# A change to a kernel

A Trainium2 kernel in raw Bass. Each change is traced through the code before it is run; then its result is given, and at the end why.

## The inputs

The reference program's inputs, by name, type and shape:

~~~text
x: float32 [8, 2048, 128]
adj: int32 [2048, 2048]
L0_gnn_W: float32 [128, 128]
L0_gnn_a: float32 [256, 1]
L0_gnn_node_weights: float32 [2048]
L0_gnn_node_bias: float32 [2048]
L0_gnn_ln_gamma: float32 [128]
L0_gnn_ln_beta: float32 [128]
L1_gnn_W_q: float32 [128, 128]
L1_gnn_W_k: float32 [128, 128]
L1_gnn_W_v: float32 [128, 128]
L1_gnn_W_o: float32 [128, 128]
L1_gnn_b_o: float32 [128]
L2_gnn_W_self: float32 [128, 128]
L2_gnn_b_self: float32 [128]
L2_gnn_W_neigh: float32 [128, 128]
L2_gnn_b_neigh: float32 [128]
L3_gnn_W: float32 [128, 128]
L3_gnn_a: float32 [256, 1]
~~~

## The kernel

This version passes the check below. Parts that the changes do not touch are left out, as marked.

~~~python
from contextlib import ExitStack
import concourse.bass as bass
from concourse import mybir
ALU = mybir.AluOpType
ACT = mybir.ActivationFunctionType
AX = mybir.AxisListType
F32 = mybir.dt.float32
F16 = mybir.dt.float16
BF16 = mybir.dt.bfloat16
I32 = mybir.dt.int32
P = 128
B = 8
N = 2048
F = 128
T = N // P
HEADS = 4
HD = F // HEADS
BANK = 512
CH = N // BANK
LN_EPS = 1e-5
SLOPE = 0.2
MASKED = 1.0e30
SHIFT_UNIT = 1024.0
class Scope:
# ... lines 25 to 27 left out
    def sb(self, name, shape, dtype=F32):
        return self.stack.enter_context(self.nc.sbuf_tensor(f"{self.name}_{name}", shape, dtype))
    def ps(self, name, shape, dtype=F32):
        return self.stack.enter_context(self.nc.psum_tensor(f"{self.name}_{name}", shape, dtype))
    def sem(self, name):
        sem = self.nc.alloc_semaphore(name=f"{self.name}_{name}")
        self.used_sems.append(sem)
        return sem
# ... lines 36 to 41 left out
def node_tiles(dram, b):
    return dram[bass.ds(b, 1)].rearrange("one (p t) f -> p (one t f)", p=P)
def flat(buf):
    return buf.rearrange("p t f -> p (t f)")
def norm_stats(nc, dve, st, tmp, done, base):
    mean2, diff, ssq, var = (tmp[:, k, :] for k in range(4))
    nc.vector.tensor_tensor(mean2, st[:, :, 1], st[:, :, 4], ALU.add).then_inc(done, 1)
    nc.vector.tensor_tensor(diff, st[:, :, 1], st[:, :, 4], ALU.subtract).then_inc(done, 1)
    nc.vector.tensor_tensor(ssq, st[:, :, 2], st[:, :, 5], ALU.add).then_inc(done, 1)
    dve.wait_ge(done, base + 2)
    nc.vector.scalar_tensor_tensor(out=diff, in0=diff, scalar=0.25, in1=diff,
                                   op0=ALU.mult, op1=ALU.mult).then_inc(done, 1)
    dve.wait_ge(done, base + 3)
    nc.vector.tensor_scalar(ssq, ssq, 1.0 / F, LN_EPS, ALU.mult, ALU.add).then_inc(done, 1)
    dve.wait_ge(done, base + 5)
    nc.vector.tensor_tensor(var, ssq, diff, ALU.add).then_inc(done, 1)
def norm_shift(nc, dve, tmp, rstd, shift, done, rooted, roots):
    dve.wait_ge(rooted, roots)
    nc.vector.scalar_tensor_tensor(out=shift, in0=tmp[:, 0, :], scalar=-0.5, in1=rstd,
                                   op0=ALU.mult, op1=ALU.mult).then_inc(done, 1)
def norm_root(nc, pool, tmp, minus_half, rstd, done, value, rooted):
    pool.wait_ge(done, value)
# ... lines 64 to 149 stand in the diff
        @block.gpsimd
        def _(pool):
# ... lines 152 to 339 stand in the diff
        s = Scope(nc, stack, name)
        ext = s.sb("ext", [P, 2 * B])
        ext_col = s.sb("ext_col", [2 * B, 1])
        ext_diag = s.sb("ext_diag", [2 * B, 2 * B])
        ones = s.sb("ones", [2 * B, P])
        ext_all = s.sb("ext_all", [P, 2 * B])
        span = s.sb("span", [P, B])
        low, high = s.sb("low", [P, B]), s.sb("high", [P, B])
        own = s.sb("own", [P, B, T])
        other = s.sb("other", [P, B, T])
        own_e, other_e, value_e = s.sb("own_e", [P, B, T]), s.sb("other_e", [P, B, T]), s.sb("value_e", [P, B, T])
        factor = s.sb("factor", [P, B, T])
        rows = s.sb("rows", [P, P])
        ext_ps = s.ps("ext_ps", [2 * B, P])
        all_ps = s.ps("all_ps", [P, 2 * B])
        rows_ps = s.ps("rows_ps", [P, P])
        ones_ready, ext_done, ext_turned, diag_done, spread = (s.sem("ones_ready"), s.sem("ext_done"), s.sem("ext_turned"),
                                                               s.sem("diag_done"), s.sem("spread"))
        span_done, exponents, factors = s.sem("span_done"), s.sem("exponents"), s.sem("factors")
        rows_turned, rows_kept, rows_stored = s.sem("rows_turned"), s.sem("rows_kept"), s.sem("rows_stored")
        block = s.block()
        s1, s2 = keep["s1"], keep["s2"]
        by_batch = [P, B, T]
        @block.gpsimd
        def _(pool):
            nc.gpsimd.memset(ones[:], 1.0).then_inc(ones_ready, 1)
        @block.vector
        def _(dve):
            nc.vector.tensor_reduce(ext[:, 0:B], s2[:], AX.X, ALU.max).then_inc(ext_done, 1)
            nc.vector.tensor_reduce(ext[:, B:2 * B], s2[:], AX.X, ALU.min, negate=True).then_inc(ext_done, 1)
            dve.wait_ge(ext_turned, 1)
            nc.vector.tensor_reduce(ext_col[:], ext_ps[:], AX.X, ALU.max).then_inc(diag_done, 1)
            dve.wait_ge(diag_done, 1)
            nc.vector.tensor_scalar(ext_diag[:], keep["ident"][0:2 * B, 0:2 * B], ext_col[:, 0:1], None, ALU.mult).then_inc(diag_done, 1)
# ... lines 374 to 376 left out
            top = ext_all[:, 0:B].unsqueeze(2).to_broadcast(by_batch)
            nc.vector.tensor_tensor(span[:], ext_all[:, 0:B], ext_all[:, B:2 * B], ALU.add).then_inc(span_done, 1)
            nc.vector.tensor_tensor(own[:], s1[:], top, ALU.add).then_inc(span_done, 1)
            nc.vector.tensor_tensor(other[:], s2[:], top, ALU.subtract).then_inc(span_done, 1)
            dve.wait_ge(span_done, 3)
            nc.vector.tensor_scalar(low[:], span[:], -CENTRE, None, ALU.mult).then_inc(span_done, 1)
            nc.vector.tensor_scalar(high[:], span[:], HEAD, None, ALU.mult).then_inc(span_done, 1)
            nc.vector.scalar_tensor_tensor(out=own[:], in0=own[:], scalar=0.0, in1=span[:].unsqueeze(2).to_broadcast(by_batch),
                                           op0=ALU.max, op1=ALU.min).then_inc(span_done, 1)
            dve.wait_ge(span_done, 7)
            nc.vector.scalar_tensor_tensor(out=own_e[:], in0=own[:], scalar=1.0 - SLOPE, in1=low[:].unsqueeze(2).to_broadcast(by_batch),
                                           op0=ALU.mult, op1=ALU.add).then_inc(exponents, 1)
            nc.vector.scalar_tensor_tensor(out=other_e[:], in0=other[:], scalar=SLOPE - 1.0,
                                           in1=low[:].unsqueeze(2).to_broadcast(by_batch), op0=ALU.mult, op1=ALU.add).then_inc(exponents, 1)
            nc.vector.tensor_tensor(value_e[:], other[:], high[:].unsqueeze(2).to_broadcast(by_batch), ALU.add).then_inc(exponents, 1)
            if first:
                nc.vector.tensor_scalar(keep["has_deg"][:], keep["rdeg"][:], 0.0, None, ALU.is_gt)
                nc.vector.tensor_scalar(keep["rdeg"][:], keep["rdeg"][:], 1.0, None, ALU.max).then_inc(span_done, 1)
                dve.wait_ge(span_done, 8)
                nc.vector.reciprocal(keep["rdeg"][:], keep["rdeg"][:])
# ... lines 397 to 407 left out
        def _(pe):
            pe.wait_ge(ext_done, 2)
            nc.tensor.transpose(ext_ps[:], ext[:], keep["ident"][:]).then_inc(ext_turned, 1)
            pe.wait_ge(ones_ready, 1)
            pe.wait_ge(diag_done, 2)
            nc.tensor.matmul(all_ps[:], ones[:], ext_diag[:], start=True, stop=True).then_inc(spread, 1)
            pe.wait_ge(factors, 1)
            nc.tensor.transpose(rows_ps[:], factor[:].rearrange("p b t -> p (b t)"), keep["ident"][:]).then_inc(rows_turned, 1)
# ... lines 416 to 420 left out
def gat_attention(nc, io, keep, name, x_in, x_out, residual_elu):
    HALF = N // 2
    IT = HALF // P
    STEPS = 4 * T
    PB = 4
    FIN = (10, 12, 14)
    STAGES = 3 if residual_elu else 1
    with ExitStack() as stack:
# ... lines 429 to 432 left out
        row = s.sb("row", [P, 2, N])
# ... lines 434 to 440 left out
        h_loaded, x_loaded = [s.sem(f"h_loaded{k}") for k in range(2)], [s.sem(f"x_loaded{k}") for k in range(2)]
        row_loaded = [[s.sem(f"row_loaded{k}{half}") for half in range(2)] for k in range(2)]
        w_ready, weighed, drained = s.sem("w_ready"), s.sem("weighed"), s.sem("drained")
        value_kept, h_scaled = s.sem("value_kept"), s.sem("h_scaled")
        rz_done, e_ready, o_ready, r_done = s.sem("rz_done"), s.sem("e_ready"), s.sem("o_ready"), s.sem("r_done")
        o_stored = [s.sem(f"o_stored{half}") for half in range(2)]
        block = s.block()
        def tile(half, it):
            return acc[:, half, it // 3, (it % 3) * (F + 1):(it % 3 + 1) * (F + 1)]
        def half_rows(dram, b, half):
            return node_tiles(dram, b)[:, half * IT * F:(half + 1) * IT * F]
        @block.sync
        def _(sp):
            def load(b, k):
                sp.dma_start(h[:, k], io["h_nodes"][bass.ds(b, 1)].rearrange("one p t f -> p (one t) f")).then_inc(h_loaded[k], 16)
                for half in range(2):
                    cols = slice(half * HALF, (half + 1) * HALF)
                    sp.dma_start(row[:, k, cols], io["u_rows"][bass.ds(b, 1), cols].partition_broadcast(P)).then_inc(row_loaded[k][half], 16)
                sp.dma_start(flat(x[:, k]), node_tiles(x_in, b)).then_inc(x_loaded[k], 16)
            def store(b, half, n):
# ... lines 461 to 464 left out
                sp.dma_start(half_rows(x_out, b, half), flat(o[:])).then_inc(o_stored[half], 16)
            load(0, 0)
            load(1, 1)
            with sp.Fori(0, B // 2) as i:
# ... lines 469 to 473 left out
                with sp.If(i < B // 2 - 1):
                    load(nc.s_assert_within(2 * i + 2, 0, B - 1, skip_runtime_bounds_check_because="only before the last i"), 0)
# ... lines 476 to 480 left out
        def _(dve):
            def stored_before(half, stores):
                dve.wait_ge(o_stored[1 - half], 16 * stores)
            def finish(k, half, n, stores, loads):
# ... lines 485 to 493 left out
                for it in range(IT):
                    add = h[:, k, half * IT + it, 0:F] if residual_elu else x[:, k, half * IT + it, :]
                    last = nc.vector.scalar_tensor_tensor(out=(y if residual_elu else o)[:, it, :], in0=tile(half, it)[:, 0:F],
# ... lines 497 to 516 left out
            with dve.Fori(0, B // 2) as i:
                for g in range(STEPS):
                    k, half, jt = g // (2 * T), g // T % 2, g % T
# ... lines 520 to 537 left out
        def _(act):
            def scale_h(b, k, loads):
# ... lines 540 to 542 left out
                for t in range(T):
                    last = nc.scalar.activation(hv[:, k, t, :], h[:, k, t, :], ACT.Copy, scale=value[:, k, t:t + 1])
# ... lines 545 to 570 left out
        def _(pe):
            pe.sem_inc(weighed, PB)
            with pe.Fori(0, B // 2) as i:
                for g in range(STEPS):
                    k, half, jt = g // (2 * T), g // T % 2, g % T
# ... lines 576 to 580 left out
                    for it in range(IT):
                        mm = nc.tensor.matmul(tile(half, it), w[:, g % PB, it * P:(it + 1) * P], hv[:, k, jt, :],
                                              start=(jt == 0 and it % 3 == 0), stop=(jt == T - 1), skip_group_check=True)
                    mm.then_inc(weighed, 1)
def nodes1(nc, io, keep):
    with ExitStack() as stack:
        s = Scope(nc, stack, "p1")
        x = [s.sb(f"x{k}", [P, T, F]) for k in range(2)]
        hn = s.sb("hn", [P, T, F])
        hT = s.sb("hT", [P, N])
# ... lines 591 to 597 left out
        rstd, shift, minus_half = s.sb("rstd", [P, T]), s.sb("shift", [P, T]), s.sb("minus_half", [P, T])
        tp_ps = s.ps("tp_ps", [P, 2, BANK])
        qk_ps = s.ps("qk_ps", [P, 4, BANK])
        v_ps = s.ps("v_ps", [P, 2, BANK])
        weights_in, consts_ready, x_loaded = s.sem("weights_in"), s.sem("consts_ready"), [s.sem(f"x_loaded{k}") for k in range(2)]
        chain, rooted, normed, turned, hT_kept = s.sem("chain"), s.sem("rooted"), s.sem("normed"), s.sem("turned"), s.sem("hT_kept")
# ... lines 604 to 607 left out
        CHAIN = NORM_STEPS + 1
# ... lines 609 to 619 left out
        def _(sp):
# ... lines 621 to 631 left out
            def first():
                load(0, 0)
                load(1, 1)
                for buf, m in ((wqk[0], "L1_gnn_W_q"), (wqk[1], "L1_gnn_W_k"), (wv, "L1_gnn_W_v")):
                    sp.dma_start(buf[:], io[m][:]).then_inc(weights_in, 16)
            def turn(b, k, i):
                if not last_two(i):
                    sp.wait_ge(normed, CH * (b + 1))
                    load(b + 2, k)
                store(b, k, i)
# ... lines 642 to 653 left out
        def _(dve):
            def stats(b, k, i):
                dve.wait_ge(x_loaded[k], 16 * (i + 1))
                for t in range(T):
                    last = nc.vector.bn_stats(st[:, t, :], x[k][:, t, :])
# ... lines 659 to 664 left out
            def split(b, k, i, q):
# ... lines 666 to 671 left out
                for g in range(2):
                    ins = nc.vector.tensor_copy(v[k][:, g, 4 * q:4 * q + 4, :, 0:HD],
                                                v_ps[:, q % 2, :].rearrange("p (t g a d) -> p g t a d", g=2, a=2, d=HD)[:, g])
                ins.then_inc(v_kept, 1)
            def first():
                stats(0, 0, 0)
                shifts(0)
            def turn(b, k, i, more=True):
                if more:
                    stats(b + 1, 1 - k, i + k)
                dve.wait_ge(stored[k], 80 * i)
                split(b, k, i, 0)
                if more:
                    shifts(b + 1)
                for q in range(1, CH):
                    split(b, k, i, q)
# ... lines 688 to 691 left out
        def _(act):
            def norm(b, k, q):
                if q == 0:
                    act.wait_ge(chain, (b + 1) * CHAIN)
                for t in range(4 * q, 4 * q + 4):
                    last = nc.scalar.activation(hn[:, t, :], x[k][:, t, :], ACT.Relu, bias=shift[:, t:t + 1], scale=rstd[:, t:t + 1])
                last.then_inc(normed, 1)
            def first():
                for q in range(CH):
                    norm(0, 0, q)
            def keep_hT(b, q):
                act.wait_ge(turned, CH * b + q + 1)
                nc.scalar.copy(hT[:, q * BANK:(q + 1) * BANK], tp_ps[:, q % 2, :]).then_inc(hT_kept, 1)
            def turn(b, k, i, more=True):
# ... lines 706 to 721 left out
        def _(pe):
            def turn_nodes(b, q):
                pe.wait_ge(normed, CH * b + q + 1)
                pe.wait_ge(hT_kept, CH * b + q + 1)
                for t in range(4 * q, 4 * q + 4):
                    mm = nc.tensor.transpose(tp_ps[:, q % 2, (t % 4) * P:(t % 4 + 1) * P], hn[:, t, :], keep["ident"][:])
                mm.then_inc(turned, 1)
            def batch(b):
                turn_nodes(b, 0)
                for q in range(CH):
# ... lines 732 to 740 left out
                    for t in range(4 * q, 4 * q + 4):
                        mm = nc.tensor.matmul(v_ps[:, q % 2, (t % 4) * P:(t % 4 + 1) * P], hT[:, t * P:(t + 1) * P], wv[:],
# ... lines 743 to 747 left out
def head_attention(nc, io, keep):
# ... lines 749 to 753 left out
    RT = T // CH
    UNITS = RT * CH
    TURN = UNITS // 4
    SLOTS = UNITS + 1
    PB, LAG = 4, 3
# ... lines 759 to 762 left out
        mbias = s.sb("mbias", [P, T, N], BF16)
# ... lines 764 to 861 left out
                    mm = nc.tensor.transpose(mx_ps[0:2 * RT, buf, 0, 0:P], mrow[:], keep["ident"][:])
# ... lines 863 to 941 left out
            def mask(g, i):
                if g in mine:
                    c, jt = g // T % CH, g % T
                    dve.wait_ge(exp_done, 2 * (BODY * i + g + 1) + SB)
                    nc.vector.tensor_tensor(w[:, g % PB], w[:, g % PB],
                                            keep["mask_t"][:, jt, c * BANK:(c + 1) * BANK].unsqueeze(1).to_broadcast([P, 2, BANK]),
                                            ALU.mult).then_inc(masked_dve, 1)
# ... lines 949 to 994 left out
def nodes2(nc, io, keep):
    GB = 4
# ... lines 997 to 1005 left out
        hn = s.sb("hn", [P, T, F])
        hT = s.sb("hT", [P, N])
        g = s.sb("g", [P, T, 2, F], F16)
        own = s.sb("own", [P, T, F])
# ... lines 1010 to 1012 left out
        bias = s.sb("bias", [P, T, F])
        st = s.sb("st", [P, T, 6])
        tmp = s.sb("tmp", [P, 4, T])
        rstd, shift, minus_half = s.sb("rstd", [P, T]), s.sb("shift", [P, T]), s.sb("minus_half", [P, T])
        ry_ps = s.ps("ry_ps", [P, 2, BANK])
        tp_ps = s.ps("tp_ps", [P, 2, BANK])
        g_ps = s.ps("g_ps", [P, GB, 2, 2 * F])
        weights_in, consts_ready, sel_ready, bias_ready = (s.sem("weights_in"), s.sem("consts_ready"), s.sem("sel_ready"),
                                                           s.sem("bias_ready"))
# ... lines 1022 to 1024 left out
        chain, rooted, normed, turned, hT_kept = s.sem("chain"), s.sem("rooted"), s.sem("normed"), s.sem("turned"), s.sem("hT_kept")
        g_done, hi_done, lo_done, own_done = s.sem("g_done"), s.sem("hi_done"), s.sem("lo_done"), s.sem("own_done")
# ... lines 1027 to 1029 left out
        CHAIN = NORM_STEPS + 1
# ... lines 1031 to 1082 left out
            def first(b):
                pool.wait_ge(x1_loaded, 16 * (b + 1))
                pool.wait_ge(x2_done, CH * b)
                nc.gpsimd.tensor_tensor(x1b[:], x1[:], bo[:].unsqueeze(1).to_broadcast([P, T, F]), ALU.add).then_inc(x1b_done, 1)
# ... lines 1087 to 1147 left out
            def first(b):
                act.wait_ge(chain, (b + 1) * CHAIN)
                act.wait_ge(turned, CH * b)
                for t in range(T):
                    last = nc.scalar.activation(hn[:, t, :], x2[:, t, :], ACT.Relu, bias=shift[:, t:t + 1], scale=rstd[:, t:t + 1])
                last.then_inc(normed, 1)
            def keep_hT(b, q):
                act.wait_ge(turned, CH * b + q + 1)
                nc.scalar.copy(hT[:, q * BANK:(q + 1) * BANK], tp_ps[:, q % 2, :]).then_inc(hT_kept, 1)
# ... lines 1157 to 1182 left out
            def first(b):
                for q in range(CH):
                    pe.wait_ge(divided, CH * b + min(q + 3, CH))
                    pe.wait_ge(x2_done, CH * b + max(q - 1, 0))
                    for t in range(4 * q, 4 * q + 4):
                        mm = nc.tensor.matmul(ry_ps[:, q % 2, (t % 4) * P:(t % 4 + 1) * P], ot[:, t * P:(t + 1) * P], wo[:],
                                              start=True, stop=True)
                    mm.then_inc(y_done, 1)
            def turn_nodes(b, q):
                pe.wait_ge(hT_kept, CH * b + q + 1)
                for t in range(4 * q, 4 * q + 4):
                    mm = nc.tensor.transpose(tp_ps[:, q % 2, (t % 4) * P:(t % 4 + 1) * P], hn[:, t, :], keep["ident"][:])
                mm.then_inc(turned, 1)
# ... lines 1196 to 1216 left out
def neighbours(nc, io, keep):
    SLOTS = 4
# ... lines 1219 to 1221 left out
        own = s.sb("own", [P, 2, T, F])
# ... lines 1223 to 1225 left out
        hn = s.sb("hn", [P, T, F])
        hT = s.sb("hT", [P, N])
# ... lines 1228 to 1233 left out
        rstd, shift, minus_half = s.sb("rstd", [P, T]), s.sb("shift", [P, T]), s.sb("minus_half", [P, T])
        dots = s.sb("dots", [P, T, 2])
        sum_ps = s.ps("sum_ps", [P, SLOTS, BANK])
        tp_ps = s.ps("tp_ps", [P, 2, BANK])
        h_ps = s.ps("h_ps", [P, 2, BANK])
        THREES = [range(t, min(t + 3, T)) for t in range(0, T, 3)]
        TH = len(THREES)
        weights_in, consts_ready, wa_done, w_ready = s.sem("weights_in"), s.sem("consts_ready"), s.sem("wa_done"), s.sem("w_ready")
# ... lines 1242 to 1244 left out
        chain, rooted, normed, turned, hT_kept = s.sem("chain"), s.sem("rooted"), s.sem("normed"), s.sem("turned"), s.sem("hT_kept")
        h_done, h_kept, scores_kept, h_stored = s.sem("h_done"), s.sem("h_kept"), s.sem("scores_kept"), s.sem("h_stored")
        block = s.block()
        CHAIN = NORM_STEPS + 1
# ... lines 1249 to 1285 left out
            def first(b, tiles):
                dve.wait_ge(own_loaded, 16 * (b + 1))
                for t in tiles:
                    dve.wait_ge(summed, T * b + t + 1)
                    nc.vector.scalar_tensor_tensor(out=part[:, t, :], in0=sum_ps[:, t % SLOTS, 0:F], scalar=keep["rdeg"][:, t:t + 1],
                                                   in1=of(own, b)[:, 0, t, :], op0=ALU.mult, op1=ALU.add).then_inc(part_done, 1)
                    dve.wait_ge(part_done, T * b + t + 1)
                    nc.vector.scalar_tensor_tensor(out=part[:, t, :], in0=sum_ps[:, t % SLOTS, F:2 * F], scalar=keep["rdeg"][:, t:t + 1],
                                                   in1=part[:, t, :], op0=ALU.mult, op1=ALU.add).then_inc(used, 1)
# ... lines 1295 to 1321 left out
            def scores(b):
                dve.wait_ge(h_kept, TH * (b + 1))
                for k, m in enumerate(("s1", "s2")):
                    nc.vector.tensor_copy(keep[m][:, bass.ds(b, 1), :], dots[:, :, k:k + 1].rearrange("p t one -> p one t")).then_inc(scores_kept, 1)
# ... lines 1326 to 1359 left out
            def first(b, tiles):
                pe.wait_ge(g_loaded, 16 * (b + 1))
                for it in tiles:
                    pe.wait_ge(used, T * b + it + 1)
                    for jt in range(T):
                        mm = nc.tensor.matmul(sum_ps[:, it % SLOTS, 0:2 * F], keep["mask_t"][:, jt, it * P:(it + 1) * P],
                                              of(g, b)[:, 0, jt, :], start=(jt == 0), stop=(jt == T - 1))
                    mm.then_inc(summed, 1)
            def turn_nodes(b, qs):
                pe.wait_ge(normed, b + 1)
                for q in qs:
                    pe.wait_ge(hT_kept, CH * b + q + 1)
                    for t in range(4 * q, 4 * q + 4):
                        mm = nc.tensor.transpose(tp_ps[:, q % 2, (t % 4) * P:(t % 4 + 1) * P], hn[:, t, :], keep["ident"][:])
                    mm.then_inc(turned, 1)
# ... lines 1375 to 1404 left out
        io[name] = nc.dram_tensor(name, shape, dtype, kind="Internal").ap()
    with ExitStack() as stack:
        s = Scope(nc, stack, "keep")
        keep = {"mask_t": s.sb("mask_t", [P, T, N], BF16), "ident": s.sb("ident", [P, P]),
                "ident16": s.sb("ident16", [P, P], BF16)}
        for name in ("s1", "s2", "u", "v", "s2_08", "s2_02"):
            keep[name] = s.sb(name, [P, B, T])
        keep["rdeg"], keep["has_deg"] = s.sb("rdeg", [P, T]), s.sb("has_deg", [P, T])
# ... lines 1413 to 1437 left out
    arrays, io = {}, {}
    for name, a in laid.items():
        arrays[f"in_{name}"] = a = _np.ascontiguousarray(a)
        io[name] = nc.dram_tensor(f"in_{name}", a.shape, _mybir.dt.from_np(a.dtype), kind="ExternalInput").ap()
# ... lines 1442 to 1445 left out
~~~

## The check

Each version is built for the chip and then run in the instruction-level simulator with its race detector on. The run must end, and the outputs must be finite and agree with the reference within bounds. A version can fail by a data race, a semaphore race, a deadlock, NaN or inf, wrong values, a read of memory that it has not written, or a refusal by the build. The simulator fills memory that was never written with NaN and refuses most reads of bytes that still belong to an earlier tile.

## Change 1, to the kernel above

~~~diff
--- before.py
+++ after.py
@@ -64,86 +64,117 @@
     nc.gpsimd.tensor_tensor(rstd, tmp[:, 3, :], minus_half, ALU.pow).then_inc(rooted, 1)
 NORM_STEPS = 7
 def masks_and_nodes0(nc, io, keep):
+    E = F + 2
+    THREES = [range(t, min(t + 3, T)) for t in range(0, T, 3)]
+    TH = len(THREES)
     with ExitStack() as stack:
         s = Scope(nc, stack, "p0")
         adj_in = s.sb("adj_in", [P, 2, N], I32)
         m01 = s.sb("m01", [P, 2, N], BF16)
-        ones_seen = s.sb("ones_seen", [P, N], BF16)
         mbias = s.sb("mbias", [P, 2, N], BF16)
-        x = s.sb("x", [P, T, F])
+        x = [s.sb(f"x{k}", [P, T, F]) for k in range(2)]
         hn = s.sb("hn", [P, T, F])
         hT = s.sb("hT", [P, N])
-        h0 = s.sb("h0", [P, T, F])
+        h0 = s.sb("h0", [P, T, E])
         h1 = s.sb("h1", [P, T, F])
         h = s.sb("h", [P, T, F + 1])
-        w = s.sb("w", [P, F])
+        w_in, w_mean, w = s.sb("w_in", [P, F]), s.sb("w_mean", [P, 1]), s.sb("w", [P, E])
         gamma = s.sb("gamma", [P, F])
         beta = s.sb("beta", [P, F])
         a12 = s.sb("a12", [P, 2, F])
+        ga = s.sb("ga", [P, 2, F])
+        products = s.sb("products", [P, 2, F])
+        ba = s.sb("ba", [P, 2])
+        ba_sum = s.sb("ba_sum", [P, 1])
         nw = s.sb("nw", [P, T])
         nw1 = s.sb("nw1", [P, T])
         nb = s.sb("nb", [P, T])
+        nb_rows = s.sb("nb_rows", [T, P])
+        nb_spread = s.sb("nb_spread", [T, T, P])
+        ones = s.sb("ones", [T, P])
+        scale = s.sb("scale", [P, T, P])
         st_x, st_h = s.sb("st_x", [P, T, 6]), s.sb("st_h", [P, T, 6])
         tmp_x, tmp_h = s.sb("tmp_x", [P, 4, T]), s.sb("tmp_h", [P, 4, T])
         rstd_x, shift_x = s.sb("rstd_x", [P, T]), s.sb("shift_x", [P, T])
-        rstd_h, shift_h = s.sb("rstd_h", [P, T]), s.sb("shift_h", [P, T])
-        dots = s.sb("dots", [P, 2, T])
-        products = s.sb("products", [P, T, F])
+        rstd_h = s.sb("rstd_h", [P, T])
+        own = s.sb("own", [P, T])
         minus_half = s.sb("minus_half", [P, T])
         mt_ps = s.ps("mt_ps", [P, 2, T, P], BF16)
         tp_ps = s.ps("tp_ps", [P, 2, BANK])
         pj_ps = s.ps("pj_ps", [P, 2, BANK])
-        weights_in, ident_zero, ident_ready = s.sem("weights_in"), s.sem("ident_zero"), s.sem("ident_ready")
-        adj_loaded, x_loaded = [s.sem(f"adj_loaded{k}") for k in range(2)], s.sem("x_loaded")
+        weights_in, consts_ready, ident_ready = s.sem("weights_in"), s.sem("consts_ready"), s.sem("ident_ready")
+        adj_loaded, x_loaded = [s.sem(f"adj_loaded{k}") for k in range(2)], [s.sem(f"x_loaded{k}") for k in range(2)]
         m01_ready, mbias_ready = s.sem("m01_ready"), s.sem("mbias_ready")
         mbias_stored = [s.sem(f"mbias_stored{k}") for k in range(2)]
-        mt_turned, mt_kept, counted = s.sem("mt_turned"), s.sem("mt_kept"), s.sem("counted")
-        nw1_ready = s.sem("nw1_ready")
+        mt_turned, mt_kept = s.sem("mt_turned"), s.sem("mt_kept")
+        nw1_ready, scale_ready, nb_turned, nb_kept, nb_ready = (s.sem("nw1_ready"), s.sem("scale_ready"), s.sem("nb_turned"),
+                                                                s.sem("nb_kept"), s.sem("nb_ready"))
+        prepared, w_ready = s.sem("prepared"), s.sem("w_ready")
         chain_x, rooted_x, chain_h, rooted_h = s.sem("chain_x"), s.sem("rooted_x"), s.sem("chain_h"), s.sem("rooted_h")
-        x_normed, x_scaled, h_turned, hT_kept = s.sem("x_normed"), s.sem("x_scaled"), s.sem("h_turned"), s.sem("hT_kept")
-        projected, h0_kept, h0_normed = s.sem("projected"), s.sem("h0_kept"), s.sem("h0_normed")
-        gamma_done, h_ready, dots_done, h_stored = s.sem("gamma_done"), s.sem("h_ready"), s.sem("dots_done"), s.sem("h_stored")
-        scores_kept = s.sem("scores_kept")
+        x_normed, h_turned, hT_kept = s.sem("x_normed"), s.sem("h_turned"), s.sem("hT_kept")
+        projected, h0_kept, h1_ready = s.sem("projected"), s.sem("h0_kept"), s.sem("h1_ready")
+        gamma_done, h_ready, h_stored = s.sem("gamma_done"), s.sem("h_ready"), s.sem("h_stored")
+        own_done, scores_kept = s.sem("own_done"), s.sem("scores_kept")
         block = s.block()
         CHAIN = NORM_STEPS + 1
+        CHAIN_H = 5
+        def batches(eng, turn):
+            turn(0, 0, 0)
+            with eng.Fori(0, B // 2 - 1) as i:
+                turn(2 * i + 1, 1, i)
+                turn(2 * i + 2, 0, i + 1)
+            turn(B - 1, 1, B // 2 - 1)
+        def last(b):
+            return isinstance(b, int) and b == B - 1
+        def first(b):
+            return isinstance(b, int) and b == 0
         @block.sync
         def _(sp):
-            def load_x(b):
-                sp.dma_start(flat(x[:]), node_tiles(io["x"], b)).then_inc(x_loaded, 16)
+            def load_x(b, k):
+                sp.dma_start(flat(x[k][:]), node_tiles(io["x"], b)).then_inc(x_loaded[k], 16)
             def load_adj(b, k):
                 rows = io["adj"].rearrange("(p t) j -> p t j", t=T)[:, bass.ds(2 * b + k, 1), :]
                 sp.dma_start(adj_in[:, k, :], rows.rearrange("p one j -> p (one j)")).then_inc(adj_loaded[k], 16)
-            def store_mbias(b):
-                for k in range(2):
-                    sp.wait_ge(mbias_ready, 2 * b + k + 1)
-                    sp.dma_start(io["mask_bias"][bass.ds((2 * b + k) * P, P), :], mbias[:, k, :]).then_inc(mbias_stored[k], 16)
+            def store_mbias(b, k):
+                sp.wait_ge(mbias_ready, 2 * b + k + 1)
+                sp.dma_start(io["mask_bias"][bass.ds((2 * b + k) * P, P), :], mbias[:, k, :]).then_inc(mbias_stored[k], 16)
             def store_h(b):
                 sp.wait_ge(h_ready, b + 1)
                 sp.dma_start(io["h_nodes"][bass.ds(b, 1)].rearrange("one p t f -> p (one t f)"), flat(h[:])).then_inc(h_stored, 16)
-            load_x(0)
+            def following(b, k):
+                sp.wait_ge(x_normed, b + 1)
+                load_x(b + 2, k)
+                for a in range(2):
+                    sp.wait_ge(m01_ready, 2 * (b + 1) + a + 1)
+                    load_adj(b + 2, a)
+                    store_mbias(b + 1, a)
+            load_x(0, 0)
+            sp.dma_start(nw[:], io["L0_gnn_node_weights"][:]).then_inc(weights_in, 16)
+            sp.dma_start(nb[:], io["L0_gnn_node_bias"][:]).then_inc(weights_in, 16)
             load_adj(0, 0)
             load_adj(0, 1)
-            sp.dma_start(w[:], io["L0_gnn_W"][:]).then_inc(weights_in, 16)
+            sp.dma_start(w_in[:], io["L0_gnn_W"][:]).then_inc(weights_in, 16)
             sp.dma_start(gamma[:], io["L0_gnn_ln_gamma"][0:1, :].partition_broadcast(P)).then_inc(weights_in, 16)
             sp.dma_start(beta[:], io["L0_gnn_ln_beta"][0:1, :].partition_broadcast(P)).then_inc(weights_in, 16)
             for k in range(2):
                 sp.dma_start(a12[:, k, :], io["L0_gnn_a"][k:k + 1, :].partition_broadcast(P)).then_inc(weights_in, 16)
-            sp.dma_start(nw[:], io["L0_gnn_node_weights"][:]).then_inc(weights_in, 16)
-            sp.dma_start(nb[:], io["L0_gnn_node_bias"][:]).then_inc(weights_in, 16)
-            def following(b):
-                sp.wait_ge(x_normed, b + 1)
-                load_x(b + 1)
-                for k in range(2):
-                    sp.wait_ge(m01_ready, 2 * b + k + 1)
-                    load_adj(b + 1, k)
-                store_mbias(b)
-            following(0)
-            with sp.Fori(0, B - 2) as j:
-                following(j + 1)
-                store_h(j)
-            store_mbias(B - 1)
-            store_h(B - 2)
-            store_h(B - 1)
+            load_x(1, 1)
+            for a in range(2):
+                sp.wait_ge(m01_ready, a + 1)
+                load_adj(1, a)
+                store_mbias(0, a)
+            following(0, 0)
+            with sp.Fori(0, B // 2 - 2) as i:
+                following(2 * i + 1, 1)
+                store_h(2 * i)
+                following(2 * i + 2, 0)
+                store_h(2 * i + 1)
+            following(B - 3, 1)
+            store_h(B - 4)
+            for a in range(2):
+                store_mbias(B - 1, a)
+            for b in range(B - 3, B):
+                store_h(b)
             for k in range(2):
                 sp.wait_ge(mbias_stored[k], 16 * B)
             sp.wait_ge(h_stored, 16 * B)
@@ -152,188 +183,214 @@
             def root_x(b):
                 norm_root(nc, pool, tmp_x, minus_half[:], rstd_x[:], chain_x, b * CHAIN + NORM_STEPS, rooted_x)
             def root_h(b):
-                norm_root(nc, pool, tmp_h, minus_half[:], rstd_h[:], chain_h, b * CHAIN + NORM_STEPS, rooted_h)
-            def affine(b):
-                pool.wait_ge(h0_normed, b + 1)
-                nc.gpsimd.tensor_tensor(h1[:], h1[:], gamma[:].unsqueeze(1).to_broadcast([P, T, F]), ALU.mult).then_inc(gamma_done, 1)
-                pool.wait_ge(gamma_done, b + 1)
-                pool.wait_ge(h_stored, 16 * b)
-                pool.wait_ge(dots_done, 2 * b)
-                nc.gpsimd.tensor_tensor(h[:, :, 0:F], h1[:], beta[:].unsqueeze(1).to_broadcast([P, T, F]),
-                                        ALU.add).then_inc(h_ready, 1)
-            nc.gpsimd.memset(minus_half[:], -0.5).then_inc(ident_zero, 1)
-            nc.gpsimd.memset(keep["ident"][:], 0.0).then_inc(ident_zero, 1)
-            nc.gpsimd.memset(keep["ident16"][:], 0.0).then_inc(ident_zero, 1)
-            nc.gpsimd.memset(h[:, :, F:F + 1], 1.0).then_inc(ident_zero, 1)
-            pool.wait_ge(ident_zero, 4)
+                norm_root(nc, pool, tmp_h, minus_half[:], rstd_h[:], chain_h, (b + 1) * CHAIN_H, rooted_h)
+            def turn(b, k, half):
+                if not last(b):
+                    root_x(b + 1)
+                root_h(b)
+            nc.gpsimd.memset(minus_half[:], -0.5).then_inc(consts_ready, 1)
+            nc.gpsimd.memset(keep["ident"][:], 0.0).then_inc(consts_ready, 1)
+            nc.gpsimd.memset(keep["ident16"][:], 0.0).then_inc(consts_ready, 1)
+            nc.gpsimd.memset(h[:, :, F:F + 1], 1.0).then_inc(consts_ready, 1)
+            nc.gpsimd.memset(ones[:], 1.0).then_inc(consts_ready, 1)
+            pool.wait_ge(consts_ready, 5)
             for m in (keep["ident"], keep["ident16"]):
                 nc.gpsimd.affine_select(out=m[:], in_=m[:], compare_op=ALU.not_equal, fill=1.0, base=0,
                                         pattern=[[-1, P]], channel_multiplier=1).then_inc(ident_ready, 1)
             root_x(0)
-            pool.wait_ge(weights_in, 16 * 7)
-            root_x(1)
-            root_h(0)
-            affine(0)
-            with pool.Fori(0, B - 2) as j:
-                root_x(j + 2)
-                root_h(j + 1)
-                affine(j + 1)
-            root_h(B - 1)
-            affine(B - 1)
+            batches(pool, turn)
         @block.vector
         def _(dve):
-            def masks(b):
-                for k in range(2):
-                    dve.wait_ge(adj_loaded[k], 16 * (b + 1))
-                    dve.wait_ge(mt_turned, 2 * b + k + 1)
-                    dve.wait_ge(counted, 2 * b + k + 1)
-                    nc.vector.tensor_scalar(m01[:, k, :].rearrange("p (t q) -> p t q", q=P),
-                                            adj_in[:, k, :].rearrange("p (q t) -> p t q", t=T), 0, None, ALU.is_gt).then_inc(m01_ready, 1)
-                for k in range(2):
-                    dve.wait_ge(m01_ready, 2 * b + k + 1)
-                    dve.wait_ge(mbias_stored[k], 16 * b)
-                    nc.vector.tensor_scalar(mbias[:, k, :], m01[:, k, :], MASKED, -MASKED,
-                                            ALU.mult, ALU.add).then_inc(mbias_ready, 1)
-            def stats_x(b):
-                dve.wait_ge(x_loaded, 16 * (b + 1))
+            def mask(b, k):
+                dve.wait_ge(adj_loaded[k], 16 * (b + 1))
+                dve.wait_ge(mt_turned, 2 * b + k + 1)
+                nc.vector.tensor_scalar(m01[:, k, :].rearrange("p (t q) -> p t q", q=P),
+                                        adj_in[:, k, :].rearrange("p (q t) -> p t q", t=T), 0, 0.0, ALU.is_gt, ALU.add,
+                                        accum_out=keep["rdeg"][:, bass.ds(2 * b + k, 1)]).then_inc(m01_ready, 1)
+                dve.wait_ge(m01_ready, 2 * b + k + 1)
+                dve.wait_ge(mbias_stored[k], 16 * b)
+                nc.vector.tensor_scalar(mbias[:, k, :], m01[:, k, :], MASKED, -MASKED,
+                                        ALU.mult, ALU.add).then_inc(mbias_ready, 1)
+            def stats_x(b, k, half):
+                dve.wait_ge(x_loaded[k], 16 * (half + 1))
                 for t in range(T):
-                    last = nc.vector.bn_stats(st_x[:, t, :], x[:, t, :])
-                last.then_inc(chain_x, 1)
+                    ins = nc.vector.bn_stats(st_x[:, t, :], x[k][:, t, :])
+                ins.then_inc(chain_x, 1)
                 dve.wait_ge(chain_x, b * CHAIN + 1)
                 norm_stats(nc, dve, st_x, tmp_x, chain_x, b * CHAIN + 1)
             def shift_of_x(b):
                 norm_shift(nc, dve, tmp_x, rstd_x[:], shift_x[:], chain_x, rooted_x, b + 1)
-            def scale_x(b):
-                dve.wait_ge(x_normed, b + 1)
+            def stats_h(b):
+                base = b * CHAIN_H
+                square, ssq, var = tmp_h[:, 0, :], tmp_h[:, 1, :], tmp_h[:, 3, :]
+                dve.wait_ge(h0_kept, TH * (b + 1) + 2)
                 for t in range(T):
-                    ins = nc.vector.tensor_scalar(hn[:, t, :], hn[:, t, :], nw1[:, t:t + 1], nb[:, t:t + 1], ALU.mult, ALU.add)
-                    if t % 4 == 3:
-                        ins.then_inc(x_scaled, 1)
-            def stats_h(b):
-                dve.wait_ge(h0_kept, CH * (b + 1) + 2)
-                for t in range(T):
-                    last = nc.vector.bn_stats(st_h[:, t, :], h0[:, t, :])
-                last.then_inc(chain_h, 1)
-                dve.wait_ge(chain_h, b * CHAIN + 1)
-                norm_stats(nc, dve, st_h, tmp_h, chain_h, b * CHAIN + 1)
-            def norm_h(b):
-                norm_shift(nc, dve, tmp_h, rstd_h[:], shift_h[:], chain_h, rooted_h, b + 1)
-                dve.wait_ge(chain_h, (b + 1) * CHAIN)
-                dve.wait_ge(h_ready, b)
-                for t in range(T):
-                    last = nc.vector.tensor_scalar(h1[:, t, :], h0[:, t, :], rstd_h[:, t:t + 1], shift_h[:, t:t + 1], ALU.mult, ALU.add)
-                last.then_inc(h0_normed, 1)
+                    ins = nc.vector.bn_stats(st_h[:, t, :], h0[:, t, 0:F])
+                ins.then_inc(chain_h, 1)
+                dve.wait_ge(chain_h, base + 1)
+                nc.vector.tensor_tensor(square, st_h[:, :, 1], st_h[:, :, 1], ALU.mult).then_inc(chain_h, 1)
+                nc.vector.tensor_tensor(ssq, st_h[:, :, 2], st_h[:, :, 5], ALU.add).then_inc(chain_h, 1)
+                dve.wait_ge(chain_h, base + 3)
+                nc.vector.tensor_scalar(ssq, ssq, 1.0 / F, LN_EPS, ALU.mult, ALU.add).then_inc(chain_h, 1)
+                dve.wait_ge(chain_h, base + 4)
+                dve.wait_ge(rooted_h, b)
+                nc.vector.tensor_tensor(var, ssq, square, ALU.add).then_inc(chain_h, 1)
             def scores(b):
-                dve.wait_ge(h_ready, b + 1)
-                dve.wait_ge(scores_kept, 2 * b)
+                dve.wait_ge(rooted_h, b + 1)
+                nc.vector.tensor_tensor(own[:], h0[:, :, F], rstd_h[:], ALU.mult).then_inc(own_done, 1)
+                nc.vector.tensor_tensor(keep["s2"][:, bass.ds(b, 1), :].rearrange("p one t -> p (one t)"), h0[:, :, F + 1], rstd_h[:],
+                                        ALU.mult).then_inc(scores_kept, 1)
+                dve.wait_ge(own_done, b + 1)
+                nc.vector.tensor_scalar(keep["s1"][:, bass.ds(b, 1), :].rearrange("p one t -> p (one t)"), own[:], ba_sum[:, 0:1], None,
+                                        ALU.add).then_inc(scores_kept, 1)
+            def affine(b):
+                dve.wait_ge(h1_ready, b + 1)
+                nc.vector.tensor_tensor(h1[:], h1[:], gamma[:].unsqueeze(1).to_broadcast([P, T, F]), ALU.mult).then_inc(gamma_done, 1)
+                dve.wait_ge(gamma_done, b + 1)
+                dve.wait_ge(h_stored, 16 * b)
+                nc.vector.tensor_tensor(h[:, :, 0:F], h1[:], beta[:].unsqueeze(1).to_broadcast([P, T, F]), ALU.add).then_inc(h_ready, 1)
+            def prepare():
+                dve.wait_ge(weights_in, 16 * 7)
+                nc.vector.tensor_reduce(w_mean[:], w_in[:], AX.X, ALU.add).then_inc(prepared, 1)
+                nc.vector.tensor_tensor(ga[:], a12[:], gamma[:].unsqueeze(1).to_broadcast([P, 2, F]), ALU.mult).then_inc(prepared, 1)
                 for k in range(2):
-                    for t in range(T):
-                        last = nc.vector.tensor_tensor_reduce(
-                            out=products[:, t, :], in0=h[:, t, 0:F], in1=a12[:, k, :], scale=1.0, scalar=0.0,
-                            op0=ALU.mult, op1=ALU.add, accum_out=dots[:, k, t:t + 1])
-                    last.then_inc(dots_done, 1)
-                    dve.wait_ge(dots_done, 2 * b + k + 1)
-                nc.vector.tensor_copy(keep["s1"][:, bass.ds(b, 1), :], dots[:, 0:1, :]).then_inc(scores_kept, 1)
-                nc.vector.tensor_copy(keep["s2"][:, bass.ds(b, 1), :], dots[:, 1:2, :]).then_inc(scores_kept, 1)
-            stats_x(0)
-            masks(0)
+                    nc.vector.tensor_tensor_reduce(out=products[:, k, :], in0=a12[:, k, :], in1=beta[:], scale=1.0, scalar=0.0,
+                                                   op0=ALU.mult, op1=ALU.add, accum_out=ba[:, k:k + 1]).then_inc(prepared, 1)
+                dve.wait_ge(prepared, 4)
+                nc.vector.tensor_scalar(w_mean[:], w_mean[:], 1.0 / F, None, ALU.mult).then_inc(prepared, 1)
+                nc.vector.tensor_tensor(ba_sum[:], ba[:, 0:1], ba[:, 1:2], ALU.add).then_inc(prepared, 1)
+                dve.wait_ge(prepared, 6)
+                nc.vector.tensor_scalar(w[:, 0:F], w_in[:], w_mean[:, 0:1], None, ALU.subtract).then_inc(w_ready, 1)
+                dve.wait_ge(w_ready, 1)
+                for k in range(2):
+                    nc.vector.tensor_tensor_reduce(out=products[:, k, :], in0=w[:, 0:F], in1=ga[:, k, :], scale=1.0, scalar=0.0,
+                                                   op0=ALU.mult, op1=ALU.add, accum_out=w[:, F + k:F + k + 1]).then_inc(w_ready, 1)
+                dve.wait_ge(nb_turned, 1)
+                nc.vector.tensor_copy(nb_rows[:], tp_ps[0:T, 0, 0:P]).then_inc(nb_kept, 1)
+                dve.wait_ge(nb_kept, 1)
+                nc.vector.tensor_tensor(nb_spread[:], nb_rows[:].unsqueeze(1).to_broadcast([T, T, P]),
+                                        keep["ident"][0:T, 0:T].unsqueeze(2).to_broadcast([T, T, P]), ALU.mult).then_inc(nb_ready, 1)
+            def turn(b, k, half):
+                if not last(b):
+                    mask(b + 1, 0)
+                    stats_x(b + 1, 1 - k, half + k)
+                stats_h(b)
+                if not last(b):
+                    shift_of_x(b + 1)
+                    mask(b + 1, 1)
+                scores(b)
+                if not first(b):
+                    affine(b - 1)
+            stats_x(0, 0, 0)
+            mask(0, 0)
             shift_of_x(0)
-            dve.wait_ge(weights_in, 16 * 7)
-            nc.vector.tensor_scalar(nw1[:], nw[:], 1.0, None, ALU.add).then_inc(nw1_ready, 1)
-            dve.wait_ge(nw1_ready, 1)
-            scale_x(0)
-            stats_x(1)
-            masks(1)
-            shift_of_x(1)
-            stats_h(0)
-            norm_h(0)
-            scale_x(1)
-            with dve.Fori(0, B - 2) as j:
-                stats_x(j + 2)
-                masks(j + 2)
-                shift_of_x(j + 2)
-                stats_h(j + 1)
-                scores(j)
-                norm_h(j + 1)
-                scale_x(j + 2)
-            stats_h(B - 1)
-            scores(B - 2)
-            norm_h(B - 1)
-            scores(B - 1)
+            prepare()
+            mask(0, 1)
+            batches(dve, turn)
+            affine(B - 1)
         @block.scalar
         def _(act):
-            def keep_masks(b):
-                for k in range(2):
-                    act.wait_ge(m01_ready, 2 * b + k + 1)
-                    act.wait_ge(counted, 2 * b + k + 2)
-                    nc.scalar.activation(ones_seen[:], m01[:, k, :], ACT.Copy,
-                                         accum_out=keep["rdeg"][:, bass.ds(2 * b + k, 1)]).then_inc(counted, 1)
-                    act.wait_ge(mt_turned, 2 * b + k + 3)
-                    nc.scalar.activation(keep["mask_t"][:, :, bass.ds((2 * b + k) * P, P)], mt_ps[:, k], ACT.Copy).then_inc(mt_kept, 1)
-            def norm_x(b):
+            def keep_mask(b, k):
+                act.wait_ge(mt_turned, 2 * b + k + 3)
+                nc.scalar.activation(keep["mask_t"][:, :, bass.ds((2 * b + k) * P, P)], mt_ps[:, k], ACT.Copy).then_inc(mt_kept, 1)
+            def norm_x(b, k):
                 act.wait_ge(chain_x, (b + 1) * CHAIN)
                 act.wait_ge(h_turned, CH * b)
                 for t in range(T):
-                    last = nc.scalar.activation(hn[:, t, :], x[:, t, :], ACT.Relu, bias=shift_x[:, t:t + 1],
-                                                scale=rstd_x[:, t:t + 1])
-                last.then_inc(x_normed, 1)
+                    ins = nc.scalar.activation(hn[:, t, :], x[k][:, t, :], ACT.Relu, bias=shift_x[:, t:t + 1],
+                                               scale=rstd_x[:, t:t + 1])
+                ins.then_inc(x_normed, 1)
             def keep_hT(b, q):
                 act.wait_ge(h_turned, CH * b + q + 1)
                 nc.scalar.copy(hT[:, q * BANK:(q + 1) * BANK], tp_ps[:, q % 2, :]).then_inc(hT_kept, 1)
-            def keep_h0(b):
-                act.wait_ge(h0_normed, b)
+            def keep_h0(b, n):
+                tiles = THREES[n]
+                act.wait_ge(projected, TH * b + n + 1)
+                nc.scalar.copy(h0[:, tiles[0]:tiles[0] + len(tiles), :],
+                               pj_ps[:, n % 2, 0:len(tiles) * E].rearrange("p (t f) -> p t f", f=E)).then_inc(h0_kept, 1)
+            def keep_nodes(b):
+                act.wait_ge(scores_kept, 2 * b)
                 keep_hT(b, 0)
-                for q in range(CH):
-                    if q + 1 < CH:
-                        keep_hT(b, q + 1)
-                    act.wait_ge(projected, CH * b + q + 1)
-                    nc.scalar.copy(h0[:, 4 * q:4 * q + 4, :],
-                                   pj_ps[:, q % 2, :].rearrange("p (t f) -> p t f", f=F)).then_inc(h0_kept, 1)
+                keep_hT(b, 1)
+                keep_h0(b, 0)
+                keep_h0(b, 1)
+                keep_hT(b, 2)
+                keep_h0(b, 2)
+                keep_hT(b, 3)
+                for n in range(3, TH):
+                    keep_h0(b, n)
+            def norm_h(b):
+                act.wait_ge(rooted_h, b + 1)
+                act.wait_ge(h_ready, b)
+                for t in range(T):
+                    ins = nc.scalar.activation(h1[:, t, :], h0[:, t, 0:F], ACT.Copy, scale=rstd_h[:, t:t + 1])
+                ins.then_inc(h1_ready, 1)
+            def turn(b, k, half):
+                keep_nodes(b)
+                keep_mask(b, 0)
+                keep_mask(b, 1)
+                if not last(b):
+                    norm_x(b + 1, 1 - k)
+                norm_h(b)
             act.sem_inc(mt_kept, 2)
             act.sem_inc(hT_kept, 2)
             act.sem_inc(h0_kept, 2)
-            act.sem_inc(counted, 2)
-            norm_x(0)
-            keep_masks(0)
-            with act.Fori(0, B - 1) as j:
-                keep_h0(j)
-                norm_x(j + 1)
-                keep_masks(j + 1)
-            keep_h0(B - 1)
+            act.wait_ge(weights_in, 16 * 7)
+            nc.scalar.activation(nw1[:], nw[:], ACT.Identity, bias=1.0).then_inc(nw1_ready, 1)
+            act.wait_ge(nw1_ready, 1)
+            act.wait_ge(ident_ready, 2)
+            for t in range(T):
+                ins = nc.scalar.activation(scale[:, t, :], keep["ident"][:], ACT.Copy, scale=nw1[:, t:t + 1])
+            ins.then_inc(scale_ready, 1)
+            norm_x(0, 0)
+            batches(act, turn)
         @block.tensor
         def _(pe):
-            def turn_masks(b):
-                for k in range(2):
-                    pe.wait_ge(m01_ready, 2 * b + k + 1)
-                    pe.wait_ge(mt_kept, 2 * b + k + 1)
-                    for t in range(T):
-                        mm = nc.tensor.transpose(mt_ps[:, k, t, :], m01[:, k, t * P:(t + 1) * P], keep["ident16"][:])
-                    mm.then_inc(mt_turned, 1)
+            def turn_mask(b, k):
+                pe.wait_ge(m01_ready, 2 * b + k + 1)
+                pe.wait_ge(mt_kept, 2 * b + k + 1)
+                for t in range(T):
+                    mm = nc.tensor.transpose(mt_ps[:, k, t, :], m01[:, k, t * P:(t + 1) * P], keep["ident16"][:])
+                mm.then_inc(mt_turned, 1)
             def turn_nodes(b, q):
-                pe.wait_ge(x_scaled, CH * b + q + 1)
                 pe.wait_ge(hT_kept, CH * b + q + 1)
+                nc.tensor.matmul(tp_ps[:, q % 2, :], ones[:], nb_spread[:, 4 * q:4 * q + 4, :].rearrange("k t p -> k (t p)"),
+                                 start=True, stop=False, skip_group_check=True)
                 for t in range(4 * q, 4 * q + 4):
-                    mm = nc.tensor.transpose(tp_ps[:, q % 2, (t % 4) * P:(t % 4 + 1) * P], hn[:, t, :], keep["ident"][:])
+                    mm = nc.tensor.matmul(tp_ps[:, q % 2, (t % 4) * P:(t % 4 + 1) * P], hn[:, t, :], scale[:, t, :],
+                                          start=False, stop=True, skip_group_check=True)
                 mm.then_inc(h_turned, 1)
-            def project(b):
+            def project(b, n):
+                pe.wait_ge(hT_kept, CH * b + THREES[n][-1] // 4 + 3)
+                pe.wait_ge(h0_kept, TH * b + n + 1)
+                for k, t in enumerate(THREES[n]):
+                    mm = nc.tensor.matmul(pj_ps[:, n % 2, k * E:(k + 1) * E], hT[:, t * P:(t + 1) * P], w[:], start=True, stop=True)
+                mm.then_inc(projected, 1)
+            def turn(b, k, half):
+                pe.wait_ge(x_normed, b + 1)
                 turn_nodes(b, 0)
-                for q in range(CH):
-                    if q + 1 < CH:
-                        turn_nodes(b, q + 1)
-                    pe.wait_ge(hT_kept, CH * b + q + 3)
-                    pe.wait_ge(h0_kept, CH * b + q + 1)
-                    for t in range(4 * q, 4 * q + 4):
-                        mm = nc.tensor.matmul(pj_ps[:, q % 2, (t % 4) * P:(t % 4 + 1) * P], hT[:, t * P:(t + 1) * P],
-                                              w[:], start=True, stop=True)
-                    mm.then_inc(projected, 1)
+                turn_nodes(b, 1)
+                project(b, 0)
+                project(b, 1)
+                turn_nodes(b, 2)
+                project(b, 2)
+                turn_nodes(b, 3)
+                for n in range(3, TH):
+                    project(b, n)
+                if not last(b):
+                    turn_mask(b + 1, 0)
+                    turn_mask(b + 1, 1)
             pe.sem_inc(mt_turned, 2)
             pe.wait_ge(ident_ready, 2)
             pe.wait_ge(weights_in, 16 * 7)
-            turn_masks(0)
-            with pe.Fori(0, B - 1) as j:
-                project(j)
-                turn_masks(j + 1)
-            project(B - 1)
+            nc.tensor.transpose(tp_ps[0:T, 0, 0:P], nb[:], keep["ident"][:]).then_inc(nb_turned, 1)
+            turn_mask(0, 0)
+            turn_mask(0, 1)
+            pe.wait_ge(consts_ready, 5)
+            pe.wait_ge(scale_ready, 1)
+            pe.wait_ge(w_ready, 3)
+            pe.wait_ge(nb_ready, 1)
+            batches(pe, turn)
 def row_shifts(nc, io, keep, name, first):
     CENTRE, HEAD = 0.65, 0.35
     with ExitStack() as stack:
~~~

### Trace

**Step 1, hunks in order.**
- Declarations: `x` becomes two buffers. `h0` widens to E=130 columns and `w` to [P,130]. `ones_seen`, `dots` and `shift_h` go. `scale`, `nb_spread`, `nb_rows`, `ones`, `ga`, `ba` and `own` arrive. PSUM tensors are unchanged. Semaphores `counted`, `x_scaled`, `dots_done` and `h0_normed` go; `x_loaded` becomes a pair.
- `sp`: loads and stores are rescheduled through `following`.
- `pool`: only `root_x` and `root_h` remain, and `affine` leaves.
- `dve`: masks count degrees by `accum_out`; `prepare`, a short `stats_h`, `scores` and `affine` run here.
- `act`: `keep_mask`, `norm_x`, `keep_nodes`, `norm_h`, `scale`.
- `pe`: bias matmul plus scaled transposes into `tp_ps`, and projection in threes into `pj_ps`.

**Step 2, space.** The large p0 buffers come to about 104 KiB (`adj_in` 16, `x` 16, nine of about 8). The `keep` tensors add about 68 KiB. That is far below the roughly 208 KiB usable. PSUM is 4+2+2 banks, exactly 8.

**Step 3, algebra.** Does the centred weight give the same norm? `w` is `w_in` minus its row mean, so h0 has mean zero over features. The two half means of `bn_stats` are then opposite, and `square` = mean² replaces 0.25·diff². Scores: column F+k is w·(gamma·a_k), times rstd, plus beta·a_k. Both constants go into `s1` through `ba_sum`. The printed lines of `row_shifts` use s1+max(s2), s2−max(s2) and max−min, which do not change under that move. The degree is `accum_out` with `ALU.add` of 0/1 values, into column 2b+k of `rdeg`. The values agree.

**Step 4, PE bias.** `nb_spread[k,t,p]` = nb_rows[k,p]·ident[k,t], so the ones matmul puts nb[p,t] in every row. It has start=True over all 512 columns of one bank; the four following matmuls have start=False and add where the bits are set. The PSUM page of the Trainium skill states exactly that behaviour. In `project` each group is a single matmul with start=True over 3·130=390 columns, so clearing bits harms no open sum.

**Step 5, PSUM handshakes.** `turn_nodes(b,q)` waits `hT_kept` ≥ 4b+q+1 with 2 seeded, so the copy of q−2 is done. `project(b,n)` waits `h0_kept` ≥ 6b+n+1 with 2 seeded; at b=1, n=0 that is 7, meaning five real copies, so n=4 of batch 0 has left bank 0. The early transpose of `nb` into `tp_ps` is read by the vector copy before `nb_ready`, which `pe` awaits. These close.

**Step 6, deadlock at the start.** `prepare` needs `weights_in` 112, and seven loads are issued: nw, nb, w_in, gamma, beta and two of a12. It also needs `nb_turned`, which `pe` gives before `turn_mask(0,0)`. `mask(1,0)` needs `mt_turned` ≥ 3, the seed 2 plus `turn_mask(0,0)`, and `adj_loaded[0]` ≥ 32, issued once `m01_ready` is 1. In the middle, `affine(1)` in turn 2 needs `h_stored` 16, and `store_h(0)` is issued after `following(1)`, which needs only turn 1. At the end, `affine(6)` needs 96, and stores 0 to 5 are issued without needing turn 7. No cycle appears.

**Step 7, h buffers.** Can `keep_h0` overwrite h0 too soon? `act.wait_ge(scores_kept, 2 * b)` covers both score writes of b−1, and the reads of `norm_h(b-1)` are covered by a chain of waits: `project(b,0)` awaits the `hT_kept` increment of `keep_hT(b,0)`, which comes after them on the scalar engine, and `keep_h0(b,0)` awaits `projected`. `rstd_h`: `root_h(b)` waits `chain_h` 5(b+1). `stats_h(b)` makes five increments and first awaits all six h0 copies of b, which follow `norm_h(b-1)` on the scalar queue. Ordered. `h1` is guarded by `h_ready` ≥ b, and `h` by `h_stored`.

**Step 8, the x chain, whose buffer doubled.** Who reads `rstd_x`? `norm_x(0,0)` on the scalar engine reads it: `scale=rstd_x[:, t:t + 1]`, after `act.wait_ge(chain_x, (b + 1) * CHAIN)`, that is 8. Who writes it next? `root_x(1)` in the first `turn` of `pool`, waiting only `chain_x` ≥ 8+7=15. `norm_root` is wholly visible: one wait, then the `pow` into `rstd`.

Does value 15 imply that `norm_x(0)` has finished? It comes from `stats_x(1, 1, 0)` on the vector engine. Its chief waits, with those before it on that queue (the loads into `adj_in` and `x[0]` that it needs stand behind no wait on `x_normed` either):
- `x_loaded[1]` ≥ 16: `load_x(1, 1)` is issued with no wait on `x_normed`.
- `mask(0,1)`: `mt_turned` ≥ 2 is the seed.
- `mask(1,0)`: `mt_turned` ≥ 3 from `turn_mask(0,0)`, whose `mt_kept` ≥ 1 is met by `act.sem_inc(mt_kept, 2)`, which stands ahead of `norm_x`.
- `mbias_stored[0]` ≥ 16: `store_mbias(0, 0)`, which needs `mbias_ready` alone.
- `shift_of_x(0)` and `prepare` wait on pool, DMA and PE work, none of it behind `norm_x(0)`.

`x_normed` is awaited only by `following` on `sp`, which comes after those loads, and by `turn` on `pe`. No path leads to `root_x(1)`.

**Step 9, did something close this before?** The old `load_x(b + 1)` stood behind `sp.wait_ge(x_normed, b + 1)` with one x buffer, so the statistics of the next batch could not start until the read of `rstd_x` was over. The second buffer removes that edge. A middle trip: `root_x(2)` depends on `x_loaded[0]` ≥ 32, hence `norm_x(0)`, and on `keep_mask(0,0)` through `mt_turned` 5, but `norm_x(1)` stands later on the scalar queue. Unordered again.

**Step 10, the neighbour `shift_x`.** `shift_of_x(b+1)` follows `stats_h(b)`, which awaits h0 copies behind `norm_x(b)`. That one is ordered; only `rstd_x` is exposed. The architecture page of the Trainium skill says engines run in parallel and synchronise only through semaphores, so timing alone does not close it.

**Step 11, weighing.** Operands, counts and values agree elsewhere. The forecast is a data race on `rstd_x`: the pool `pow` of `root_x(b+1)` against the scalar reads of `norm_x(b)`, first possible at b=0. Actual timing may separate them, so values could well remain right, but no semaphore orders the pair and the race detector should report it.

Verdict before the run: it fails with a data race (chance of passing: 6 in 100).

### Result

The version failed with a data race.

~~~text
RaceCondition: Single-core race (core 0)
WRITE(p0_rstd_x) without proper synchronization with prior op READ(p0_rstd_x) which is Activation instruction #18, but this WRITE is only synchronized with Activation instructions through #0.
Prior Instruction I-739 : ACT Activation wait:S[p0_h_turned]>=0 out=[dt.float32@p0_hn_set:[[2048, 128], [1, 128]]] in=[dt.float32@p0_x0_set:[[2048, 128], [1, 128]], dt.float32@p0_shift_x_set:[[16, 128], [1, 1]], dt.float32@p0_rstd_x_set:[[16, 128], [1, 1]], 0] func=ActivationFunctionType.Relu 
Current Instruction I-236 :  PL TensorTensor wait:S[p0_chain_x]>=15 out=[dt.float32@p0_rstd_x_set:[[16, 128], [1, 16]]] in=[dt.float32@p0_tmp_x_set+48:[[64, 128], [1, 16]], dt.float32@p0_minus_half_set:[[16, 128], [1, 16]]] op=AluOpType.pow  update:S[p0_rooted_x]++1
~~~

## Trying a fix

Step 8 found this fault: I-236 is the `pow` of `root_x(1)`, waiting only `p0_chain_x` >= 15, and I-739, Activation #18, is a read of `p0_rstd_x` in `norm_x(0, 0)`. The repair tried here makes `pool` await `x_normed` before each later `root_x`.

~~~diff
--- before.py
+++ after.py
@@ -187,4 +187,5 @@
             def turn(b, k, half):
                 if not last(b):
+                    pool.wait_ge(x_normed, b + 1)
                     root_x(b + 1)
                 root_h(b)
~~~

`norm_x(b)` raises `x_normed` to b+1 on its last read of `rstd_x`, so each later `pow` follows those reads, and both x buffers stay. No cycle is seen: `norm_x(b)` needs `root_x(b)` and work of turn b-1, never `root_x(b + 1)`. Only the scalar engine raises `x_normed`, in order, so the count is safe. The remaining risk is a second fault hidden behind this early one. Chance of passing: 88 in 100.

The patched version passed the check.

The run confirms that the added wait orders the two accesses and that no second fault showed behind the first; the patched version was not run on a chip. The patch cures the fault. It gives up any overlap of `root_x(b + 1)` with `norm_x(b)`, which a single `rstd_x` cannot allow; both `x` buffers stay. A second `rstd_x` buffer would be another place to mend.

## Why change 1 failed

Inside one block, with no barrier between the two, a buffer that one engine reads may be overwritten by another only after a semaphore wait that covers the read; the architecture page of the Trainium skill says that engines synchronise only through semaphores. Before the change, two waits on `x_normed` gave that order as a side effect: the one before the reload of the single `x` buffer, and the `dve.wait_ge(x_normed, b + 1)` in `scale_x(b)`, which stood ahead of `stats_x(b + 1)` on the vector queue. The change took both out of the path to `root_x(b + 1)`, and nothing in it replaced them. A chip could be harmed: a late `norm_x` could read the next batch's `rstd_x`.

The trace in hindsight. The forecast was right, and step 8 decided it. The result settles the doubt for b=0; step 9's middle trip, `root_x(2)` against `norm_x(1)`, is not named by the message, but the wait in `turn` of the patched version covers it too. Step 9 names only one of the two old edges: it misses the wait in `scale_x`, so the second `x` buffer alone would not have opened the race. Step 4 is loose on the width: each matmul of `project` writes 130 columns, and 390 is the sum of three.

To carry over. When a single buffer becomes a pair, list the small per-batch tensors that stayed single and find which of them were ordered only through the old buffer's reload wait or through another wait that the change removes.
